# A change to a kernel

A Trainium2 kernel in Tile. Each change is traced through the code before it is run; then its result is given, and at the end why.

## The inputs

From the reference program:

~~~python
kernel_name = 'mk_seq_preln_d1_jaxref_r8_71c02e'
~~~

The reference program's inputs, by name, type and shape:

~~~text
L0_attn_x: float32 [2, 1024, 256]
L0_attn_q_kernel: float32 [256, 256]
L0_attn_k_kernel: float32 [256, 64]
L0_attn_v_kernel: float32 [256, 64]
L0_attn_out_kernel: float32 [256, 256]
L0_ffn_gate_w: float32 [60, 256]
L0_ffn_shared_gate_w: float32 [1, 256]
L0_ffn_w13: float32 [60, 352, 256]
L0_ffn_w2: float32 [60, 256, 176]
L0_ffn_se_gate_up_w: float32 [1408, 256]
L0_ffn_se_down_w: float32 [256, 704]
~~~

## The kernel

This version passes the check below. Parts that the changes do not touch are left out, as marked.

~~~python
from contextlib import ExitStack
import concourse.bass as bass
import concourse.tile as tile
from concourse import mybir
from concourse.masks import make_identity
from concourse._compat import with_exitstack
F32 = mybir.dt.float32
BF16 = mybir.dt.bfloat16
I32 = mybir.dt.int32
AF = mybir.ActivationFunctionType
ALU = mybir.AluOpType
AX = mybir.AxisListType
PSUM = bass.MemoryType.PSUM
P = 128
B, T, C = 2, 1024, 256
NT = B * T // P
TPB = T // P
NH, NKV, H = 16, 4, 16
G = NH // NKV
CC = C // P
QB = 512
NQ = T // QB
E, I = 60, 176
ISH = 704
NC2 = -(-ISH // P)
TOPK = 4
IB = I - P
W1C = 2 * P + 64 + IB
LN_EPS = 1e-5
RMS_EPS = 1e-6
FB = 512
RB = 4
CAPS = [208] * 6 + [192] * 4 + [176] * 8 + [160] * 10 + [144] * 8 + [128] * 24
CAP = max(CAPS)
SP = CAP // 2
ES = NT * P
OB = -(-(ES - min(CAPS)) // P)
SLT, TOK = C, C + TOPK
XA = 4
WA = 8
XR = C + 16
NEWTON = 3
PACE = mybir.DependencyInfo(mybir.DependencyClass.Sync, mybir.DependencyReason.SCHED_ONLY)
NONE = 1e6
# ... lines 45 to 60 left out
):
# ... lines 62 to 64 left out
    def pool(name, bufs, side="left", space=None):
        kw = {"side": side} if space is None else {"space": space}
        s = ExitStack()
        return s.enter_context(tc.tile_pool(name=name, bufs=bufs, reuse_waits="tile", **kw)), s
    const = ctx.enter_context(tc.tile_pool(name="const", bufs=1, side="left"))
    small = ctx.enter_context(tc.tile_pool(name="small", bufs=4, side="left"))
    wpool = ctx.enter_context(tc.tile_pool(name="wpool", bufs=WA, side="left"))
    acc = const.tile([P, NT, C], F32, name="acc")
    ident = const.tile([P, P], F32, name="ident")
    wgate_sb = const.tile([P, CC, E + 1], F32, name="wgate_sb")
    dram = ctx.enter_context(tc.tile_pool(name="dram", bufs=1, space=bass.MemoryType.DRAM))
    xg = dram.tile([E * ES + 2 * P, XR], F32, name="xg")
    yt = dram.tile([TOPK * NT * P, C], F32, name="yt")
    def row_stats(src, mv, i):
        st = small.tile([P, nc.vector.BN_STATS_DIM], F32, tag="st", name=f"st{i}")
        nc.vector.bn_stats(st, src)
        nc.vector.bn_aggr(mv, st)
    def rsqrt_of(dst, v):
        dims = list(v.shape)
        kind = "".join(str(n) for n in dims[1:])
        y = small.tile(dims, F32, tag=f"rs_y{kind}", name="rs_y")
        t = small.tile(dims, F32, tag=f"rs_t{kind}", name="rs_t")
# ... lines 87 to 95 left out
    share = const.tile([P, P], F32, name="share")
    nc.gpsimd.memset(share, 1.0 / C)
    tables = const.tile([P, 1], F32, name="tables")
    nc.scalar.activation(tables, share[:, 0:1], AF.Exp)
    make_identity(nc, ident)
    ends_of, ends_s = pool("ends", 1, "right")
    att, att_s = pool("att", 1, "right")
    pj, pj_s = pool("pj", 2, "right")
    xT_sb = pj.tile([P, CC, NT * P], F32, name="xT_sb", bufs=1)
    wqkv_sb = pj.tile([P, CC, NH * H + 2 * NKV * H], F32, name="wqkv_sb", bufs=1)
# ... lines 106 to 110 left out
    rope_sb = pj.tile([P, TPB, 2 * H], F32, name="rope_sb", bufs=1)
    nc.scalar.dma_start(rope_sb, rope)
    odd_sb = const.tile([P, 1], I32, name="odd_sb")
    nc.sync.dma_start(odd_sb, odd)
    wout_sb = ends_of.tile([P, G // 2, C], F32, name="wout_sb")
    nc.sync.dma_start(wout_sb, wout)
    nc.sync.dma_start(wgate_sb, wgate.rearrange("(c p) n -> p c n", p=P))
    tri_sb = const.tile([P, P], F32, name="tri_sb")
    nc.sync.dma_start(tri_sb, tri)
    for a, b in ((RB, TPB), (TPB, NT)):
        nc.sync.dma_start(
            xT_sb[:, :, a * P : b * P], xtr[:, a * P : b * P].rearrange("(c p) n -> p c n", p=P)
        )
        nc.sync.dma_start(acc[:, a:b, :], xt[:, a:b, :])
    kpad = [pj.tile([P, RB, H + NKV * 2 * H], F32, name=f"kpad{i}", bufs=1) for i in range(2)]
    vaug = att.tile([P, NT, NKV, 3 * H], F32, name="vaug")
# ... lines 127 to 129 left out
    void = pj.tile([SP, 2, XR], F32, name="void", bufs=1)
# ... lines 131 to 135 left out
    zero = pj.tile([P, 2, C], F32, name="zero", bufs=1)
# ... lines 137 to 140 left out
    base = const.tile([P, E], F32, name="base")
    slotid = const.tile([P, E, 2], F32, name="slotid")
    keyrow = const.tile([P, E], F32, name="keyrow")
    keycol = const.tile([E, 1], F32, name="keycol")
    down = const.tile([E, E], F32, name="down")
    expno = const.tile([E, P], F32, name="expno")
    slot1 = const.tile([P, 1], F32, name="slot1")
    rowno = const.tile([P, OB], F32, name="rowno")
    kplace = const.tile([P, TOPK], F32, name="kplace")
    tokno = const.tile([P, NT], F32, name="tokno")
# ... lines 151 to 168 left out
    tri_b = const.tile([P, P], BF16, name="tri_b")
    nc.gpsimd.tensor_copy(tri_b, tri_sb)
    ones_b = const.tile([P, P], BF16, name="ones_b")
    nc.gpsimd.memset(ones_b, 1.0)
    ones_f = const.tile([E, P], F32, name="ones_f")
    nc.gpsimd.memset(ones_f, 1.0)
    pad = const.tile([P, RB, 8 - TOPK], F32, name="pad")
    for f in range(8 - TOPK):
        nc.gpsimd.memset(pad[:, :, f : f + 1], -1.0 - f)
    took = const.tile([P, NT, E], BF16, name="took")
    before = const.tile([P, NT + 1, E], BF16, name="before")
    nc.gpsimd.memset(before[:, 0, :], 0.0)
    mv2 = const.tile([P, NT, 2], F32, name="mv2")
    rstd2 = const.tile([P, NT], F32, name="rstd2")
    sg = const.tile([P, NT], F32, name="sg")
    wk = const.tile([P, NT, TOPK], F32, name="wk")
    cnt = const.tile([P, E], F32, name="cnt")
    nblk = const.tile([1, E + 1], I32, name="nblk")
    over = const.tile([P, E], F32, name="over")
    cap0 = const.tile([1, E], I32, name="cap0")
    start = const.tile([P, E], F32, name="start")
    byrank = const.tile([1, E], I32, name="byrank")
    mv = const.tile([P, NT, 2], F32, name="mv")
    ss = const.tile([P, 3, NT], F32, name="ss")
    rqk = const.tile([P, 3, NT], F32, name="rqk")
    qk0, qk0_s = pool("qk0", 1, "left")
    qT = [(qk0, att)[b].tile([P, G // 2, T], F32, name=f"qT{b}") for b in range(B)]
    kT = [(qk0, att)[b].tile([P, 2, T], F32, name=f"kT{b}") for b in range(B)]
# ... lines 197 to 199 left out
    def bank(n, name):
        return ps_misc.tile([P, n], F32, tag="misc", name=name)
    def any_bank(n, name):
        return ps_sc.tile([P, 2 * QB], F32, tag="sc", name=name)[:, 0:n]
    def warm(n):
        to = bank(P, "warm")
        for _ in range(n):
            nc.tensor.matmul(to, lhsT=ident, rhs=ident, start=True, stop=True)
    def center(a, b):
        mean = any_bank(b - a, f"wmean{a}")
        for c in range(CC):
            nc.tensor.matmul(
                mean, lhsT=share, rhs=wqkv_sb[:, c, a:b], start=c == 0, stop=c == CC - 1
            )
        nc.vector.tensor_tensor(
            wqkv_sb[:, :, a:b],
            wqkv_sb[:, :, a:b],
            mean[:, None, :].to_broadcast([P, CC, b - a]),
            ALU.subtract,
        )
    HH = H // 2
    TURNS = ((0, HH, H), (HH, 0, H + HH))
    def project_to(to, i, c0, n):
        for c in range(CC):
            nc.tensor.matmul(
                to,
                lhsT=xT_sb[:, c, i * P : (i + 1) * P],
                rhs=wqkv_sb[:, c, c0 : c0 + n],
                start=c == 0,
                stop=c == CC - 1,
            )
    def variance(tiles):
        for i in tiles:
            row_stats(acc[:, i, :], mv[:, i, :], i)
        of = slice(tiles[0], tiles[-1] + 1)
        nc.vector.tensor_scalar_add(ss[:, 2, of], mv[:, of, 1], LN_EPS)
    def norm(tiles, a, n):
        of = slice(tiles[0], tiles[-1] + 1)
        v = small.tile([P, 3, RB], F32, tag="ms", name=f"ms{tiles[0]}_{a}")[:, 0:n]
        for s in range(n):
            if a + s == 2:
                nc.vector.tensor_copy(v[:, s], ss[:, 2, of])
            else:
                nc.vector.scalar_tensor_tensor(
                    v[:, s],
                    ss[:, 2, of],
                    (RMS_EPS, H * RMS_EPS)[a + s],
                    ss[:, a + s, of],
                    ALU.mult,
                    ALU.add,
                )
        rsqrt_of(rqk[:, a : a + n, of], v)
    def rope_of(tiles):
        return rope_sb[:, tiles[0] % TPB : tiles[0] % TPB + len(tiles), :]
    def key_tiles(n):
        kv = pj.tile([P, RB, 2, NKV, H], F32, tag="kv", bufs=1, name=f"kv{n}")
        k1 = pj.tile([P, RB, NKV, H], F32, tag="k1", bufs=1, name=f"k1_{n}")
        k2 = pj.tile([P, RB, NKV, H], F32, tag="k2", bufs=1, name=f"k2_{n}")
        return kv, k1, k2
    def turn_keys(tiles, uk, k1, k2):
        pos = rope_of(tiles)
        nc.vector.tensor_tensor(
            k1, uk, pos[:, :, None, 0:H].to_broadcast([P, RB, NKV, H]), ALU.mult
        )
        for to, fr, s0 in TURNS:
            nc.vector.tensor_tensor(
                k2[:, :, :, to : to + HH],
                uk[:, :, :, fr : fr + HH],
                pos[:, :, None, s0 : s0 + HH].to_broadcast([P, RB, NKV, HH]),
                ALU.mult,
            )
        pad = kpad[tiles[0] // RB % 2][:, :, H:].rearrange("p t (g w) -> p t g w", g=NKV)
        nc.vector.tensor_add(pad[:, :, :, 0:H], k1, k2)
    def values(tiles, kv):
        for k, i in enumerate(tiles):
            nc.vector.tensor_scalar_mul(
                vaug[:, i].rearrange("p g (w h) -> p g w h", w=3)[:, :, 0:3:2, :],
                kv[:, k, 1][:, :, None, :].to_broadcast([P, NKV, 2, H]),
                rqk[:, 2, i : i + 1],
            )
    def keys(tiles, jj, bank, copy):
        tp = bank(RB * P, f"ktp{tiles[0]}_{jj}").rearrange("p (t n) -> p t n", t=RB)
        for k in range(RB):
            nc.tensor.transpose(
                tp[:, k, :], kpad[tiles[0] // RB % 2][:, k, H - H * jj :][:, 0:P], ident
            )
        c0 = tiles[0] % TPB * P
        copy(
            kT[tiles[0] // TPB][:, jj, c0 : c0 + RB * P], tp.rearrange("p t n -> p (t n)")
        )
    def queries(i, n, q, bank, copy):
        tp = bank(n * (G // 2) * P, f"qtp{i}").rearrange("p (j t n) -> p j t n", j=G // 2, t=n)
        for t in range(n):
            for jp in range(G // 2):
                nc.tensor.transpose(tp[:, jp, t, :], q[:, t, jp * P : (jp + 1) * P], ident)
        c0 = i % TPB * P
        copy(
            qT[i // TPB][:, :, c0 : c0 + n * P], tp.rearrange("p j t n -> p j (t n)")
        )
    def heads(u):
        return u.rearrange("p t (n h) -> p t n h", h=H)
    def project_first():
        tiles = range(RB)
        pos = rope_of(tiles)
        two = [P, 2, NH, H]
        pq = {}
        for k in range(0, RB, 2):
            pq[k] = any_bank(2 * NH * H, f"pq{k}").rearrange("p (t n) -> p t n", t=2)
            for t in range(2):
                project_to(pq[k][:, t], k + t, 0, NH * H)
        variance(tiles)
        t2 = pj.tile([P, RB, NH * H], F32, tag="t2", bufs=1, name="t2_0")
        for k in range(0, RB, 2):
            for t in range(2):
                sq = pj.tile([P, NH * H], F32, tag="sq", bufs=1, name=f"sq{k + t}")
                nc.scalar.activation(
                    sq,
                    pq[k][:, t],
                    AF.Square,
                    scale=(NH * H) ** -0.5,
                    accum_out=ss[:, 0, k + t : k + t + 1],
                )
            of_k = pos[:, k : k + 2]
            q1 = pj.tile([P, 2, NH * H], F32, tag="q1", name=f"q1_{k}")
            nc.vector.tensor_tensor(
                heads(q1), heads(pq[k]), of_k[:, :, None, 0:H].to_broadcast(two), ALU.mult
            )
            for to, fr, s0 in TURNS:
                nc.vector.tensor_tensor(
                    heads(t2[:, k : k + 2])[:, :, :, to : to + HH],
                    heads(pq[k])[:, :, :, fr : fr + HH],
                    of_k[:, :, None, s0 : s0 + HH].to_broadcast([P, 2, NH, HH]),
                    ALU.mult,
                )
            (nc.vector if k else nc.gpsimd).tensor_tensor(
                t2[:, k : k + 2], q1, t2[:, k : k + 2], ALU.add
            )
        pk = any_bank(RB * 2 * NKV * H, "pk0").rearrange("p (t n) -> p t n", t=RB)
        for k in tiles:
            project_to(pk[:, k], k, NH * H, 2 * NKV * H)
        kv, k1, k2 = key_tiles(0)
        nc.scalar.copy(kv.rearrange("p t w g h -> p t (w g h)"), pk)
        for k in tiles:
            sq = pj.tile([P, NKV * H], F32, tag="sqk1", bufs=1, name=f"sqk{k}")
            nc.scalar.activation(
                sq,
                kv[:, k, 0].rearrange("p g h -> p (g h)"),
                AF.Square,
                scale=NKV**-0.5,
                accum_out=ss[:, 1, k : k + 1],
            )
        warm(11)
        turn_keys(tiles, kv[:, :, 0], k1, k2)
        keys(tiles, 0, any_bank, nc.scalar.copy)
        keys(tiles, 1, any_bank, nc.scalar.copy)
        warm(7)
        norm(tiles, 0, 3)
        for k in tiles:
            r = rqk[:, 0, k : k + 1]
            if k < 2:
                nc.vector.tensor_scalar_mul(t2[:, k], t2[:, k], r)
            else:
                nc.scalar.activation(t2[:, k], t2[:, k], AF.Copy, scale=r)
        for k in tiles:
            queries(k, 1, t2[:, k : k + 1], any_bank, (nc.vector.tensor_copy, nc.scalar.copy)[k % 2])
        values(tiles, kv)
    def project(tiles):
        copy = nc.vector.tensor_copy
        set_ = tiles[0] // RB
        of = slice(tiles[0], tiles[-1] + 1)
        b = tiles[0] // TPB
        if b == 1:
            for k in range(0, RB, 2):
                variance(tiles[k : k + 2])
                yield
        pk = bank(RB * 2 * NKV * H, f"pk{set_}").rearrange("p (t n) -> p t n", t=RB)
        for k, i in enumerate(tiles):
            project_to(pk[:, k], i, NH * H, 2 * NKV * H)
        kv, k1, k2 = key_tiles(set_)
        copy(kv.rearrange("p t w g h -> p t (w g h)"), pk)
        uk = kv[:, :, 0]
        of_k = uk.rearrange("p t g h -> p t (g h)")
        def square_keys():
            sq = pj.tile([P, RB, NKV * H], F32, tag="sqk", bufs=1, name=f"sqk{set_}")
            nc.vector.scalar_tensor_tensor(sq, of_k, 1.0 / NKV, of_k, ALU.mult, ALU.mult)
            nc.vector.tensor_reduce(ss[:, 1, of], sq, AX.X, ALU.add)
        if b == 0:
            turn_keys(tiles, uk, k1, k2)
            square_keys()
            variance(tiles)
        else:
            square_keys()
            yield
            norm(tiles, 1, 2)
            yield
            values(tiles, kv)
            nc.vector.tensor_tensor(
                of_k, of_k, rqk[:, 1, of, None].to_broadcast([P, RB, NKV * H]), ALU.mult
            )
            yield
            turn_keys(tiles, uk, k1, k2)
        yield
        for jj in range(2):
            keys(tiles, jj, bank, copy)
            if b == 0 and jj == 0:
                norm(tiles, 1, 2)
                values(tiles, kv)
            yield
        u = pj.tile([P, RB, NH * H], F32, tag="u", bufs=1, name=f"u{set_}")
        t2 = pj.tile([P, RB, NH * H], F32, tag="t2", bufs=1, name=f"t2_{set_}")
        pos = rope_of(tiles)
        for k in range(0, RB, 2):
            pq = bank(2 * NH * H, f"pq{tiles[k]}").rearrange("p (t n) -> p t n", t=2)
            for t in range(2):
                project_to(pq[:, t], tiles[k + t], 0, NH * H)
            copy(u[:, k : k + 2], pq)
            for t in (k, k + 1):
                sq = pj.tile([P, NH * H], F32, tag="sq", bufs=1, name=f"sq{tiles[t]}")
                nc.vector.scalar_tensor_tensor(
                    sq,
                    u[:, t],
                    1.0 / (NH * H),
                    u[:, t],
                    ALU.mult,
                    ALU.mult,
                    accum_out=ss[:, 0, tiles[t] : tiles[t] + 1],
                )
            for to, fr, s0 in TURNS:
                for t in (k, k + 1):
                    nc.gpsimd.tensor_tensor(
                        heads(t2[:, t : t + 1])[:, 0, :, to : to + HH],
                        heads(u[:, t : t + 1])[:, 0, :, fr : fr + HH],
                        pos[:, t, None, s0 : s0 + HH].to_broadcast([P, NH, HH]),
                        ALU.mult,
                    )
            yield
        norm(tiles, 0, 1)
        yield
        for k in range(0, RB, 2):
            for t in (k, k + 1):
                i = tiles[t]
                rq = rqk[:, 0, i : i + 1]
                q1 = pj.tile([P, 2, NH * H], F32, tag="q1", name=f"q1_{i}")[:, 0]
                q1 = q1.rearrange("p (n h) -> p n h", h=H)
                nc.vector.scalar_tensor_tensor(
                    q1,
                    heads(u[:, t : t + 1])[:, 0],
                    rq,
                    pos[:, t, None, 0:H].to_broadcast([P, NH, H]),
                    ALU.mult,
                    ALU.mult,
# ... lines 451 to 455 left out
            yield
            queries(tiles[k], 2, t2[:, k : k + 2], bank, copy)
            yield
    def scores(b, qb, jp, jj, s):
        t0, s0 = qb * QB, s * P
        scs = []
        for half in range(2):
            sc = ps_sc.tile([P, 2, QB], F32, tag="sc", name="sc")
            scs.append(sc)
            for gg in range(2):
                r = 32 * (2 * half + gg)
                nc.tensor.matmul(
                    sc[:, gg, :],
                    lhsT=kT[b][r : r + 32, jj, s0 : s0 + P],
                    rhs=qT[b][r : r + 32, jp, t0 : t0 + QB],
                    start=True,
                    stop=True,
                )
        es = []
        exps.clear()
        i = b * TPB + s
        for sc in scs:
            ex = att.tile([P, 2, QB], F32, tag="ex", bufs=4, name="ex")
            exps.append(
                nc.scalar.activation(ex, sc, AF.Exp, scale=rqk[:, 1, i : i + 1] if b == 0 else 1.0)
            )
            es.append(ex)
        return es
    SWAP = [(m + H) % 32 for m in range(32)]
    slow = []
    later = []
    exps = []
    weighs = []
    num = den = None
    def group_end(av, encT, jp, jj):
        nonlocal num, den
        if jj == 0:
            num = ends_of.tile([P, QB], F32, tag="num", bufs=2, name="num")
            den = ends_of.tile([P, QB], F32, tag="den", bufs=2, name="den")
            nc.vector.tensor_copy(num, av)
            slow.append(lambda d=den, n=num: nc.vector.stream_shuffle(d, n, SWAP))
            return
        while slow:
            slow.pop(0)()
        n, d = num, den
        den2 = ends_of.tile([P, QB], F32, tag="den2", bufs=1, name="den2")
        nc.vector.copy_predicated(n, odd_sb.to_broadcast([P, QB]), av)
        nc.vector.stream_shuffle(den2, av, SWAP)
        slow.append(lambda: nc.vector.copy_predicated(d, odd_sb.to_broadcast([P, QB]), den2))
        for c in range(0, QB, P):
            slow.append(lambda c=c: nc.vector.reciprocal(d[:, c : c + P], d[:, c : c + P]))
            if c // P % 2:
                h = slice(c - P, c + P)
                slow.append(lambda h=h: nc.vector.tensor_mul(encT[:, jp, h], n[:, h], d[:, h]))
    def out_step(i, t, encT):
        def step():
            po = bank(2 * C, f"po{i}").rearrange("p (t c) -> p t c", t=2)
            for k in range(2):
                for jp in range(G // 2):
                    nc.tensor.matmul(
                        po[:, k, :],
                        lhsT=encT[:, jp, (t + k) * P : (t + k + 1) * P],
                        rhs=wout_sb[:, jp, :],
                        start=jp == 0,
                        stop=jp == G // 2 - 1,
                    )
            nc.vector.tensor_add(acc[:, i : i + 2, :], po, acc[:, i : i + 2, :])
        return step
    scatters = []
    def route(n, tiles, gap, copy):
        nt = len(tiles)
        of_n = slice(tiles[0], tiles[-1] + 1)
        def rtile(tag, width, bufs=2):
            return rw.tile([P, RB, width], F32, tag=tag, bufs=bufs, name=f"{tag}{n}")[:, 0:nt, :]
        for k, i in enumerate(tiles):
            row_stats(acc[:, i, :], mv2[:, i, :], i)
            if k % 2:
                yield
        v = small.tile([P, nt], F32, tag="var2", name=f"var2_{n}")
# ... lines 535 to 551 left out
        for k in range(0, nt, 2):
            tp = bank(2 * CC * P, f"tp2_{tiles[k]}").rearrange("p (c t n) -> p c t n", c=CC, t=2)
            for t in range(2):
                for c in range(CC):
                    nc.tensor.transpose(
                        tp[:, c, t, :], xs[:, tiles[k + t], c * P : (c + 1) * P], ident
                    )
            copy(
                x2T[:, :, tiles[k] * P : (tiles[k] + 2) * P],
                tp.rearrange("p c t n -> p c (t n)"),
            )
            yield
        lp = bank(nt * 64, f"lg{n}").rearrange("p (t e) -> p t e", t=nt)
        for t, i in enumerate(tiles):
            for c in range(CC):
                nc.tensor.matmul(
# ... lines 568 to 574 left out
        nmx = small.tile([P, RB], F32, tag="nmx", name=f"nmx{n}")[:, 0:nt]
        nc.vector.tensor_reduce(nmx, lg[:, :, 0:E], AX.X, ALU.max)
        ex = rtile("rex", E)
        nc.vector.tensor_tensor(
            ex, lg[:, :, 0:E], nmx[:, :, None].to_broadcast([P, nt, E]), ALU.subtract
        )
        nc.scalar.activation(ex, ex, AF.Exp)
# ... lines 582 to 585 left out
        sm = small.tile([P, RB], F32, tag="sm", name=f"sm{n}")[:, 0:nt]
        nc.vector.tensor_reduce(sm, ex, AX.X, ALU.add)
        nc.vector.reciprocal(sm, sm)
        pr = rtile("pr", E + 4)
        nc.vector.tensor_mul(pr[:, :, 0:E], ex, sm[:, :, None].to_broadcast([P, nt, E]))
        nc.gpsimd.tensor_copy(pr[:, :, E : E + 4], pad[:, 0:nt, :])
        yield
# ... lines 593 to 609 left out
        yield
        pos = bank(nt * 64, f"pos{n}").rearrange("p (t e) -> p t e", t=nt)
        for t, i in enumerate(tiles):
            nc.tensor.matmul(
                pos[:, t, 0:E], lhsT=tri_b, rhs=took[:, i, :], start=True, stop=False
# ... lines 615 to 619 left out
        nc.vector.tensor_tensor(
            slot, pos[:, :, 0:E], base[:, None, :].to_broadcast([P, nt, E]), ALU.add
        )
        nc.vector.tensor_mul(slot, slot, mk)
        yield
        at = rtile("at", 8, 3)
        for t, i in enumerate(tiles):
            nc.vector.max(at[:, t, :], slot[:, t, :])
        a4 = at[:, :, 0:TOPK]
# ... lines 629 to 631 left out
        def send(t, k, behind_of):
            i = tiles[t]
            at_ = const.tile([P, 1], I32, name=f"idx{i}_{k}")
# ... lines 635 to 637 left out
            if behind_of is not None:
                tc.add_manual_dep(a.ins, behind_of.ins.name, PACE, reason="scatters by turns")
            s = nc.gpsimd.indirect_dma_start(
                out=xg[:, :],
                out_offset=bass.IndirectOffsetOnAxis(ap=at_, axis=0),
                in_=xs[:, i, :],
                in_offset=None,
                bounds_check=E * ES - 1,
                oob_is_err=False,
# ... lines 647 to 649 left out
            tc.add_to_no_dep_group("scatter", s.ins)
            scatters.append(s)
        for t in range(nt):
            for k in range(TOPK):
                later.append(lambda behind_of=None, t=t, k=k: send(t, k, behind_of))
        def weigh(t, i):
            hit = rw.tile([P, E], F32, tag="hit", name=f"hit{n}")
            for k in range(TOPK):
                nc.vector.scalar_tensor_tensor(
                    hit,
                    slot[:, t, :],
                    at[:, t, k : k + 1],
                    cw[:, t, :],
                    ALU.is_equal,
                    ALU.mult,
                    accum_out=wk[:, i, k : k + 1],
                )
        for t, i in enumerate(tiles):
            weighs.append(lambda t=t, i=i: weigh(t, i))
    key = {}
    def count(bank):
        tot = bank(E + 1, "tot")
        nc.tensor.matmul(
            tot[:, 0:E], lhsT=ones_b, rhs=before[:, NT, :], start=True, stop=True
# ... lines 674 to 686 left out
        ahead_of = rk.tile([E, E], F32, name="ahead_of")
        nc.vector.tensor_scalar(ahead_of, keyrow[0:E, :], keycol, 1.0, ALU.is_lt, ALU.mult)
        behind_it = rk.tile([E, 1], F32, name="behind_it")
        nc.vector.tensor_reduce(behind_it, ahead_of, AX.X, ALU.add)
        has = rk.tile([E, E], F32, name="has")
        nc.vector.tensor_scalar(has, down, behind_it, 1.0, ALU.is_equal, ALU.mult)
        key["ahead_of"], key["has"] = ahead_of, has
    def ranks(bank):
        who = bank(2 * E, "who")
        nc.tensor.matmul(who[:, 0:E], lhsT=expno, rhs=key["has"], start=True, stop=True)
        nc.tensor.matmul(
# ... lines 698 to 700 left out
        rank = rk.tile([P, E], F32, name="rank")
# ... lines 702 to 712 left out
        caps = rk.tile([P, E], F32, name="caps")
        nc.vector.memset(caps, float(min(CAPS)))
        for r in range(1, E):
            if CAPS[r] < CAPS[r - 1]:
                step = rk.tile([P, E], F32, name=f"step{r}")
# ... lines 718 to 725 left out
        more = rk.tile([1, E, OB], F32, name="more_b")
        nc.vector.tensor_tensor(
            more,
            over[0:1, :, None].to_broadcast([1, E, OB]),
            rowno[0:1, None, :].to_broadcast([1, E, OB]),
            ALU.is_gt,
        )
        blks = rk.tile([1, E + 1], F32, name="blks")
# ... lines 734 to 737 left out
    def shared(blocks, sw, ps_sg, ps_so):
        def ups(n, hs):
            for m in range(NC2):
                last = m == NC2 - 1
                ps = []
                for part in range(1 if last else 2):
                    p = ps_sg.tile([P, FB], F32, tag=f"sg{part}", name=f"sg{n}_{m}_{part}")
                    c0 = (2 * m + part) * P
                    for c in range(CC):
# ... lines 747 to 752 left out
                        )
                    ps.append(p)
                    if part == 0:
                        r = 64 if last else P
# ... lines 757 to 762 left out
        def downs(n, hs):
            for t in range(FB // P):
                i = n * (FB // P) + t
                po = ps_so.tile([P, C], F32, tag="so", name=f"so{i}")
                for m in range(NC2):
# ... lines 768 to 773 left out
                    )
                added.append(
                    nc.vector.scalar_tensor_tensor(
                        acc[:, i, :], po, sg[:, i : i + 1], acc[:, i, :], ALU.mult, ALU.add
                    )
                )
                yield
        ahead = None
        for n in blocks:
            hs = sw.tile([P, NC2, FB], F32, tag="hs", name=f"hs{n}")
            nc.gpsimd.memset(hs[64:P, NC2 - 1, :], 0.0)
            yield from ups(n, hs)
            if ahead is not None:
                yield from downs(*ahead)
            ahead = (n, hs)
        yield from downs(*ahead)
    def up(xT, w, h, n, ps_gu, name):
        ab = ps_gu.tile([P, 2, P * 2], F32, tag="gua", name=f"gua{name}")
        ps = {"ga": ab[:, 0, :], "ua": ab[:, 1, :]}
        ps["gub"] = ps_gu.tile([P, P * 2], F32, tag="gub", name=f"gub{name}")
# ... lines 794 to 807 left out
    def send_back(y, at):
        s = nc.gpsimd.indirect_dma_start(
            out=yt[:, :],
            out_offset=bass.IndirectOffsetOnAxis(ap=at, axis=0),
            in_=y,
            in_offset=None,
            bounds_check=TOPK * NT * P - 1,
            oob_is_err=False,
# ... lines 816 to 818 left out
        tc.add_to_no_dep_group("back", s.ins)
        scattered.append(s)
    def place(dst, rows, me):
        n = rows.shape[0]
        k0 = small.tile([n, 1], F32, tag="k0", name="k0")
        hit = small.tile([n, TOPK], F32, tag="wh", name="wh")
        nc.vector.scalar_tensor_tensor(
            hit, rows[:, SLT : SLT + TOPK], me, kplace[0:n, :], ALU.is_equal, ALU.mult,
            accum_out=k0,
        )
        nc.vector.tensor_add(dst, k0, rows[:, TOK : TOK + 1])
# ... lines 830 to 838 left out
    def expert_at(r):
        if r not in nos:
            nos[r] = nc.values_load(
                byrank[0:1, r : r + 1],
                engines=(mybir.EngineType.SP,),
                min_val=0,
                max_val=E - 1,
            )
        return nos[r]
    def bring(k):
        no = expert_at(turn_of[k])
        w = wpool.tile([P, CC * W1C + 2 * C], F32, tag="w", name=f"w{k}")
        nc.sync.dma_start(w, wexp[bass.ds(no, 1)].rearrange("o p c -> p (o c)"))
        ws.append(w)
    order = [
        (b, qb, jp, jj, s)
        for b in range(B)
        for qb in range(NQ)
        for jp in range(G // 2)
        for jj in range(2)
        for s in range(TPB)
    ]
    with tc.manual_schedule(engines={mybir.EngineType.PE}), ExitStack() as both:
        both.enter_context(
            tc.manual_schedule(
                engines={mybir.EngineType.Activation, mybir.EngineType.DVE, mybir.EngineType.Pool}
            )
        )
        warm(5)
        center(0, NH * H)
        center(NH * H, 3 * P)
        project_first()
        late = project(range(RB, TPB))
        R = len(order)
        RQ = R // (B * NQ)
        behind = [(0, late)]
        for k in (2, 3):
            behind.append((0, project(range(k * RB, (k + 1) * RB))))
        ends = []
        def fill(r):
            if ends and ends[0][0] <= r:
                ends.pop(0)[1]()
                return
            while behind and behind[0][0] <= r:
                try:
                    next(behind[0][1])
                    return
                except StopIteration:
                    behind.pop(0)
        encT = av = None
        ahead = scores(*order[0])
        for r, (b, qb, jp, jj, s) in enumerate(order):
            if r == R // B:
                for _, steps in behind:
                    assert next(steps, R) == R
                behind.clear()
                pj_s.close()
                qk0_s.close()
                fc, fc_s = pool("fc", 1, "left")
                xs = fc.tile([P, NT, XR], F32, name="xs")
                nc.gpsimd.memset(xs[:, :, C:XR], 0.0)
                x2T = fc.tile([P, CC, NT * P], F32, name="x2T")
                ws1_sb = fc.tile([P, CC, 2 * ISH], F32, name="ws1_sb")
                nc.sync.dma_start(ws1_sb, ws1.rearrange("(c p) n -> p c n", p=P))
                ws2_sb = fc.tile([P, NC2, C], F32, name="ws2_sb")
                nc.sync.dma_start(ws2_sb, ws2.rearrange("(c p) n -> p c n", p=P))
                rw, rw_s = pool("rw", 2, "left")
                for n in range(B * NQ - 1):
                    tiles = range(n * RB, (n + 1) * RB)
                    behind.append(
                        ((n + 1) * RQ + 8, route(n, tiles, 3, nc.vector.tensor_copy))
                    )
            es = ahead
            if r + 1 < R:
                ahead = scores(*order[r + 1])
            if r != 1 and s < TPB - 1:
                fill(r)
            if jp == 0 and jj == 0 and s == 0:
                encT = ends_of.tile(
                    [P, G // 2, QB], F32, tag="encT", bufs=1, name=f"encT{b}_{qb}"
                )
            if s == 0:
                av = ps_av.tile([P, QB], F32, tag="av", name=f"av{b}_{qb}_{jp}_{jj}")
            for g in range(NKV):
                nc.tensor.matmul(
                    av[32 * g : 32 * g + 32, :],
                    lhsT=vaug[:, b * TPB + s, g, H * jj : H * jj + 32],
                    rhs=es[g // 2][:, g % 2, :],
                    start=s == 0,
                    stop=s == TPB - 1,
                )
            if s == TPB - 1:
                group_end(av, encT, jp, jj)
                if jp == 1 and jj == 1:
                    for t in range(0, QB // P, 2):
                        i = (b * T + qb * QB) // P + t
                        ends.append((r + 9 if r + 1 < R else R + 2 + t, out_step(i, t, encT)))
            elif slow:
                slow.pop(0)()
            elif weighs:
                weighs.pop(0)()
            if later:
                later.pop(0)(exps[-1])
        for piece in slow:
            piece()
        slow.clear()
        ps_av_s.close()
        ps_sc_s.close()
# ... lines 947 to 949 left out
        def bank(n, name):
            turns[0] += 1
            of = (ps_misc, ps_m2)[turns[0] % 2]
            return of.tile([P, n], F32, tag="misc", name=name)
# ... lines 954 to 957 left out
        rest = [
            route(NT // RB - 1 + k, range(NT - RB + k * h, NT - RB + (k + 1) * h), 1, nc.scalar.copy)
            for k in range(2)
        ]
# ... lines 962 to 965 left out
        def order_experts():
            count(bank)
            yield
            steps = ranks(bank)
            next(steps)
            for k in range(WA):
                bring(k)
            yield
            yield from steps
# ... lines 975 to 979 left out
        half = len(blocks) // 2
        for r, _ in enumerate(shared(blocks[:half], sw, ps_sg, ps_so)):
            if ends:
                fill(R + r)
            for k, steps in enumerate(rest):
                if r >= 3 + 3 * k and next(steps, R) == R:
                    went[k] = True
            if all(went):
                next(ranked, None)
            for _ in range(1 if r < 2 * (2 * NC2 - 1) else 2):
                if later or weighs and r >= 12:
                    (later or weighs).pop(0)()
        assert not ends and all(went) and next(ranked, R) == R
        for piece in later + weighs:
            piece()
        sp_s.close()
        both.close()
        rk_s.close()
        for s in (ps_so_s, ps_sg_s, ps_m2_s, ps_misc_s, sw_s, rw_s, ends_s):
            s.close()
        eh, eh_s = pool("eh", 1, "right")
        hbuf = [eh.tile([P, 2, CAP], F32, name=f"hbuf{i}") for i in range(3)]
# ... lines 1002 to 1007 left out
        def tile_of(cap):
            return (cap // 2, 2) if cap > P else (cap, 1)
        def rows_of(r):
            rows, n = tile_of(CAPS[r])
            no = expert_at(r)
            xe = ew.tile([P, 2, XR], F32, tag="xe", bufs=XA + 3, name=f"xe{r}")[0:rows, 0:n, :]
            nc.sync.dma_start(
                xe, xg[bass.ds(no * ES, CAPS[r]), :].rearrange("(t p) c -> p t c", p=rows)
            )
            return xe
        def turned(r, xe):
            rows, n = tile_of(CAPS[r])
            tp = ps_x.tile([P, CC, CAP], F32, tag="tpe", name=f"tpe{r}")[:, :, 0 : CAPS[r]]
# ... lines 1021 to 1027 left out
            xT = ew.tile([P, CC, CAP], F32, tag="xT", name=f"xT{r}")[:, :, 0 : CAPS[r]]
            nc.vector.tensor_copy(xT, tp)
            return xT
        def second(r, w, h, xe):
            rows, n = tile_of(CAPS[r])
            dst = ew.tile([P, 2], I32, tag="dst", name=f"dst{r}")[0:rows, :]
            for t in range(n):
                place(dst[:, t : t + 1], xe[:, t, :], slotid[0:rows, r, t : t + 1])
            po = ps_y.tile([P, 2, C], F32, tag="ye", name=f"ye{r}")[0:rows, 0:n, :]
            ys = ew.tile([P, 2, C], F32, tag="ys", name=f"ys{r}")[0:rows, 0:n, :]
            for t in range(n):
                for k in range(2):
# ... lines 1040 to 1045 left out
                    )
            nc.scalar.copy(ys, po)
            for t in range(n):
                send_back(ys[:, t, :], dst[:, t : t + 1])
        with tc.manual_schedule(
            engines={mybir.EngineType.Activation, mybir.EngineType.DVE, mybir.EngineType.SP}
        ):
# ... lines 1053 to 1058 left out
            xTs[1] = turned(turn_of[1], xes[1])
            ahead = None
            for k, r in enumerate(turn_of):
                h = hbuf[k % 3]
                up(xTs.pop(k), ws[k], h, CAPS[r], ps_gu, f"{r}")
                last = (r, ws[k], h, xes.pop(k))
                if k + 2 < E:
                    xTs[k + 2] = turned(turn_of[k + 2], xes[k + 2])
                if ahead is not None:
                    second(*ahead)
                ahead = last
                if k + XA < E:
                    xes[k + XA] = rows_of(turn_of[k + XA])
                if 1 <= k and WA + k - 1 < E:
                    bring(WA + k - 1)
            second(*ahead)
    def over_block(e, j, c0, w):
        r0 = nc.snap(e * ES + c0 + j * P)
        xo = ew.tile([P, XR], F32, tag="xo", bufs=1, name="xo")
        nc.sync.dma_start(xo, xg[bass.ds(r0, P), :])
        ok = small.tile([P, 1], I32, tag="ok", name="ok")
        nc.vector.tensor_tensor(ok, rowno[:, bass.ds(j, 1)], over[:, bass.ds(e, 1)], ALU.is_lt)
        xz = ew.tile([P, XR], F32, tag="xz", bufs=1, name="xz")
        nc.gpsimd.memset(xz, 0.0)
        nc.gpsimd.memset(xz[:, TOK : TOK + 1], NONE)
        nc.vector.copy_predicated(xz, ok.to_broadcast([P, XR]), xo)
        me = small.tile([P, 1], F32, tag="me", name="me")
        nc.vector.tensor_add(me, rowno[:, bass.ds(j, 1)], start[:, bass.ds(e, 1)])
        dst = ew.tile([P, 1], I32, tag="dst", name="dst_o")
        place(dst, xz, me)
        tp = ps_x.tile([P, CC, P], F32, tag="tpe", name="tpe_o")
        for c in range(CC):
            nc.tensor.transpose(tp[:, c, :], xz[:, c * P : (c + 1) * P], ident)
        xT = ew.tile([P, CC, P], F32, tag="xT", name="xT_o")
        nc.scalar.copy(xT, tp)
        h = hbuf[0]
        up(xT, w, h, P, ps_gu, "_o")
        po = ps_y.tile([P, C], F32, tag="ye", name="ye_o")
# ... lines 1097 to 1104 left out
        ys = ew.tile([P, C], F32, tag="ys", name="ys_o")
# ... lines 1106 to 1108 left out
    with tc.If(most > 0):
        with tc.For_i(0, E) as e:
            n_e = nc.values_load(nblk[0:1, bass.ds(e, 1)], min_val=0, max_val=OB)
            with tc.If(n_e > 0):
                w = wpool.tile([P, CC * W1C + 2 * C], F32, tag="w", name="w_o")
# ... lines 1114 to 1125 left out
    def gather(i):
        got = gw.tile([P, TOPK, C], F32, tag="got", name=f"got{i}")
        rows = yt.rearrange("(k n p) c -> n p k c", k=TOPK, p=P)
        nc.sync.dma_start(got, rows[i])
        for k in range(TOPK):
            nc.vector.scalar_tensor_tensor(
                acc[:, i, :], got[:, k, :], wk[:, i, k : k + 1], acc[:, i, :], ALU.mult, ALU.add
            )
    with tc.manual_schedule(engines={mybir.EngineType.PE, mybir.EngineType.DVE}):
        todo = list(range(NT))
        for r, _ in enumerate(shared(blocks[half:], sw, ps_sg, ps_so)):
            if r >= 4 and todo and r % 3 != 2:
                i = todo.pop(0)
                gather(i)
                if i < TPB and i % 2:
                    nc.scalar.dma_start(ot[:, i - 1 : i + 1, :], acc[:, i - 1 : i + 1, :])
        for i in todo:
            gather(i)
    for i in range(TPB, NT):
        nc.sync.dma_start(ot[:, i, :], acc[:, i, :])
    for s in (ps_so_s, ps_sg_s, sw_s, gw_s, fc_s):
        s.close()
def _laid_out(inputs):
# ... lines 1149 to 1171 left out
    inv_freq = np.float32(1.0) / np.float32(10000.0) ** fraction
    angle = np.arange(T, dtype=np.float32)[:, None] * inv_freq[None, :]
    sin, cos = np.sin(angle), np.cos(angle)
    rope = np.concatenate([cos, cos, -sin, sin], 1).astype(np.float32)
    q = a["q_kernel"].reshape(C, NKV, G // 2, 2 * H).transpose(0, 2, 1, 3).reshape(C, NH * H)
    wout = a["out_kernel"].reshape(NKV, G // 2, 2 * H, C).transpose(0, 2, 1, 3)
    return {
        "x": a["x"],
        "xtr": a["x"].reshape(B * T, C).T,
# ... lines 1181 to 1185 left out
        "ws2": ws2,
        "rope": rope.reshape(TPB, P, 2 * H).transpose(1, 0, 2),
        "odd": (np.arange(P) // H % 2).astype(np.int32)[:, None],
        "tri": np.triu(np.ones((P, P), np.float32), 1),
    }
def kernel(**inputs):
# ... lines 1192 to 1196 left out
    for name, a in _laid_out(inputs).items():
        a = np.ascontiguousarray(a)
        arrays[f"in_{name}_dram"] = a
        args.append(
            nc.dram_tensor(
# ... lines 1202 to 1204 left out
    args.append(nc.dram_tensor("out_0_dram", (B, T, C), F32, kind="ExternalOutput").ap())
    with tile.TileContext(nc) as tc:
        attention_moe_kernel(tc, *args)
    r = run_bass_kernel_spmd(nc, [arrays], core_ids=[0])
    return r.results[0]["out_0_dram"]
~~~

## The check

Each version is built for the chip and then run in the instruction-level simulator with its race detector on. The run must end, and the outputs must be finite and agree with the reference within bounds. A version can fail by a data race, a semaphore race, a deadlock, NaN or inf, wrong values, a read of memory that it has not written, or a refusal by the build. The simulator fills memory that was never written with NaN and refuses most reads of bytes that still belong to an earlier tile. Tile gives a tile its slot at its first write; tiles of one tag take their slots in the order in which the code first writes them, while other ready work may be reordered; a deadlock over slots is found when the kernel is built.

## Change 1, to the kernel above

~~~diff
--- before.py
+++ after.py
@@ -252,10 +252,9 @@
     def rope_of(tiles):
         return rope_sb[:, tiles[0] % TPB : tiles[0] % TPB + len(tiles), :]
     def key_tiles(n):
-        kv = pj.tile([P, RB, 2, NKV, H], F32, tag="kv", bufs=1, name=f"kv{n}")
         k1 = pj.tile([P, RB, NKV, H], F32, tag="k1", bufs=1, name=f"k1_{n}")
         k2 = pj.tile([P, RB, NKV, H], F32, tag="k2", bufs=1, name=f"k2_{n}")
-        return kv, k1, k2
+        return k1, k2
     def turn_keys(tiles, uk, k1, k2):
         pos = rope_of(tiles)
         nc.vector.tensor_tensor(
@@ -337,7 +336,8 @@
         pk = any_bank(RB * 2 * NKV * H, "pk0").rearrange("p (t n) -> p t n", t=RB)
         for k in tiles:
             project_to(pk[:, k], k, NH * H, 2 * NKV * H)
-        kv, k1, k2 = key_tiles(0)
+        kv = pj.tile([P, RB, 2, NKV, H], F32, tag="kv", name="kv0")
+        k1, k2 = key_tiles(0)
         nc.scalar.copy(kv.rearrange("p t w g h -> p t (w g h)"), pk)
         for k in tiles:
             sq = pj.tile([P, NKV * H], F32, tag="sqk1", bufs=1, name=f"sqk{k}")
@@ -348,11 +348,23 @@
                 scale=NKV**-0.5,
                 accum_out=ss[:, 1, k : k + 1],
             )
-        warm(11)
-        turn_keys(tiles, kv[:, :, 0], k1, k2)
-        keys(tiles, 0, any_bank, nc.scalar.copy)
-        keys(tiles, 1, any_bank, nc.scalar.copy)
-        warm(7)
+        ahead = range(RB, TPB)
+        pk = bank(RB * 2 * NKV * H, "pk1").rearrange("p (t n) -> p t n", t=RB)
+        for k, i in enumerate(ahead):
+            project_to(pk[:, k], i, NH * H, 2 * NKV * H)
+        kv_a = pj.tile([P, RB, 2, NKV, H], F32, tag="kv", name="kv1")
+        nc.scalar.copy(kv_a.rearrange("p t w g h -> p t (w g h)"), pk)
+        u_a = pj.tile([P, RB, NH * H], F32, tag="u", bufs=1, name="u1")
+        pq_a = {}
+        for k, to in ((0, any_bank), (2, bank)):
+            pq_a[k] = to(2 * NH * H, f"pq{RB + k}").rearrange("p (t n) -> p t n", t=2)
+            for t in range(2):
+                project_to(pq_a[k][:, t], ahead[k + t], 0, NH * H)
+            if k == 0:
+                nc.scalar.copy(u_a[:, 0:2], pq_a[0])
+                turn_keys(tiles, kv[:, :, 0], k1, k2)
+                keys(tiles, 0, any_bank, nc.scalar.copy)
+                keys(tiles, 1, any_bank, nc.scalar.copy)
         norm(tiles, 0, 3)
         for k in tiles:
             r = rqk[:, 0, k : k + 1]
@@ -362,8 +374,10 @@
                 nc.scalar.activation(t2[:, k], t2[:, k], AF.Copy, scale=r)
         for k in tiles:
             queries(k, 1, t2[:, k : k + 1], any_bank, (nc.vector.tensor_copy, nc.scalar.copy)[k % 2])
+        nc.scalar.copy(u_a[:, 2:4], pq_a[2])
         values(tiles, kv)
-    def project(tiles):
+        return kv_a, u_a
+    def project(tiles, kv=None, u=None):
         copy = nc.vector.tensor_copy
         set_ = tiles[0] // RB
         of = slice(tiles[0], tiles[-1] + 1)
@@ -372,11 +386,13 @@
             for k in range(0, RB, 2):
                 variance(tiles[k : k + 2])
                 yield
-        pk = bank(RB * 2 * NKV * H, f"pk{set_}").rearrange("p (t n) -> p t n", t=RB)
-        for k, i in enumerate(tiles):
-            project_to(pk[:, k], i, NH * H, 2 * NKV * H)
-        kv, k1, k2 = key_tiles(set_)
-        copy(kv.rearrange("p t w g h -> p t (w g h)"), pk)
+        if kv is None:
+            pk = bank(RB * 2 * NKV * H, f"pk{set_}").rearrange("p (t n) -> p t n", t=RB)
+            for k, i in enumerate(tiles):
+                project_to(pk[:, k], i, NH * H, 2 * NKV * H)
+            kv = pj.tile([P, RB, 2, NKV, H], F32, tag="kv", name=f"kv{set_}")
+            copy(kv.rearrange("p t w g h -> p t (w g h)"), pk)
+        k1, k2 = key_tiles(set_)
         uk = kv[:, :, 0]
         of_k = uk.rearrange("p t g h -> p t (g h)")
         def square_keys():
@@ -405,14 +421,17 @@
                 norm(tiles, 1, 2)
                 values(tiles, kv)
             yield
-        u = pj.tile([P, RB, NH * H], F32, tag="u", bufs=1, name=f"u{set_}")
+        made = u is not None
+        if not made:
+            u = pj.tile([P, RB, NH * H], F32, tag="u", bufs=1, name=f"u{set_}")
         t2 = pj.tile([P, RB, NH * H], F32, tag="t2", bufs=1, name=f"t2_{set_}")
         pos = rope_of(tiles)
         for k in range(0, RB, 2):
-            pq = bank(2 * NH * H, f"pq{tiles[k]}").rearrange("p (t n) -> p t n", t=2)
-            for t in range(2):
-                project_to(pq[:, t], tiles[k + t], 0, NH * H)
-            copy(u[:, k : k + 2], pq)
+            if not made:
+                pq = bank(2 * NH * H, f"pq{tiles[k]}").rearrange("p (t n) -> p t n", t=2)
+                for t in range(2):
+                    project_to(pq[:, t], tiles[k + t], 0, NH * H)
+                copy(u[:, k : k + 2], pq)
             for t in (k, k + 1):
                 sq = pj.tile([P, NH * H], F32, tag="sq", bufs=1, name=f"sq{tiles[t]}")
                 nc.vector.scalar_tensor_tensor(
@@ -498,9 +517,13 @@
         while slow:
             slow.pop(0)()
         n, d = num, den
+        both = ends_of.tile([P, QB], F32, tag="both", bufs=1, name="both")
         den2 = ends_of.tile([P, QB], F32, tag="den2", bufs=1, name="den2")
-        nc.vector.copy_predicated(n, odd_sb.to_broadcast([P, QB]), av)
-        nc.vector.stream_shuffle(den2, av, SWAP)
+        nc.vector.tensor_copy(both, av)
+        slow.append(
+            lambda: nc.vector.copy_predicated(n, odd_sb.to_broadcast([P, QB]), both)
+        )
+        slow.append(lambda: nc.vector.stream_shuffle(den2, both, SWAP))
         slow.append(lambda: nc.vector.copy_predicated(d, odd_sb.to_broadcast([P, QB]), den2))
         for c in range(0, QB, P):
             slow.append(lambda c=c: nc.vector.reciprocal(d[:, c : c + P], d[:, c : c + P]))
@@ -867,8 +890,7 @@
         warm(5)
         center(0, NH * H)
         center(NH * H, 3 * P)
-        project_first()
-        late = project(range(RB, TPB))
+        late = project(range(RB, TPB), *project_first())
         R = len(order)
         RQ = R // (B * NQ)
         behind = [(0, late)]
~~~

### Trace

1. Hunks in order.
- `key_tiles` no longer makes `kv`. Tag "kv" in `pj` loses `bufs=1` and takes the pool's default of 2.
- `project_first` makes `kv0`. It drops `warm(11)` and `warm(7)`, and projects tiles 4..7 early into `pk1` (misc), `pq4` (sc) and `pq6` (misc). These are copied on ScalarE to `kv_a` and `u_a`, which are returned.
- `project` accepts `kv` and `u`, and skips the projections when they are given.
- `group_end` copies `av` to a new SBUF tile `both`. The predicated copy and the shuffle become queued pieces of `slow`.
- The call site becomes `project(range(RB, TPB), *project_first())`.

2. Space: one more "kv" buffer is 4\*2\*4\*16\*4 = 2048 bytes per partition, and `both` is 512\*4 = 2048. The total cannot be formed, because pools and tiles on left-out lines belong to it; the growth is small.

3. Slots of "kv". `kv0` is last read by `values(tiles, kv)` at the end of `project_first`. `kv1` is written before that and needs the second slot, which the default of 2 gives. `kv2` takes `kv0`'s slot in set 2, long after `values`. The order of first writes is kv0, kv1, kv2, kv3, so no slot is needed before its last reader has been issued.

4. Slot of "u": `u1` is first written in `project_first` and last read in the late generator. `u2` comes only when that generator is exhausted, since `fill` takes `behind[0]` until StopIteration. Tag "t2": `t2_0` is read by `queries(k, 1, ...)` inside `project_first`, and `t2_1` is first written later. Both close.

5. Could PSUM slots block the new order? The number of buffers of `ps_sc` and `ps_misc` is on left-out lines. On the printed lines, `pk1` is copied out by `nc.scalar.copy(kv_a...)` before `pq6` is projected. `pq4` is copied out at `k == 0` before the key transposes ask for sc banks. `pq6` stays in misc until `nc.scalar.copy(u_a[:, 2:4], pq_a[2])`, and nothing between asks for a misc bank, since `keys` and `queries` get `any_bank`. No request waits on a reader issued behind it on the same queue. Each output is 512 fp32, and the Trainium skill puts one bank at 2 KiB, so the shapes fit one bank.

6. Does the late generator still keep time? For b == 0 its first yields are unchanged: turned keys, then `keys` jj=0 with `norm` and `values`, then jj=1. `fill(0)` and `fill(2)` give the first two steps; `scores(*order[4])` is issued at r = 3 and needs `kT` of tiles 4..7 for jj=0. That was issued at r = 2. It holds.

7. `u_a` and `kv_a` are written whole: `u_a[:, 0:2]` and `u_a[:, 2:4]`, and all of `kv_a`. The returned pair lands in `kv, u` in that order. The removed warm-ups wrote only a scratch bank that nothing read.

8. `group_end`: are the captured names right? `n`, `d`, `both` and `den2` are locals of that call, and `both` shadows the outer ExitStack only inside the function. `both` is written by `tensor_copy` before either queued piece reads it. The next jj=1 call flushes `slow` before writing `both` again. VectorE may read PSUM and write SBUF, so the copy is legal.

9. The number of pieces. Before: one predicated copy, four reciprocals and two multiplies, 7 in all. Now it is 9, in the order pred(n), shuffle, pred(d), rec0, rec1, mul0, rec2, rec3, mul1. Here mul0 writes `encT[:, jp, 0:256]` and mul1 writes `encT[:, jp, 256:512]`.

10. How many pops come before the reader? Until the next jj=1 end only `elif slow: slow.pop(0)()` pops, and only when s is not 7. R = 128. The first block (b=0, qb=0) ends at r = 31, with jp=1, jj=1, s=7. There `ends` receives (40, t=0) and (40, t=2). Trips r = 32..38 have s = 0..6 and make 7 pops: pred(n) at 32, shuffle 33, pred(d) 34, rec0 35, rec1 36, mul0 37, rec2 38. Left over: rec3 and mul1.

11. Does r = 39 flush them? It has s=7 with jj=0, and that branch of `group_end` appends a shuffle and returns before `while slow`. The `elif slow` is not reached. So `slow` is rec3, mul1, shuffle.

12. At r = 40 (s=0) `fill(r)` runs before the pop. `ends[0][0] <= r` holds, so out_step t=0 runs, reading `encT[:, jp, 0:256]` for jp 0 and 1. For jp=1 that was written by mul0 at 37. Then the pop issues rec3.

13. At r = 41 (s=1) `fill(41)` runs first and takes (40, t=2). Its matmuls read `encT[:, jp, (t + k) * P : (t + k + 1) * P]`, columns 256..511, for jp = 0 and 1. For jp=1 the writer is mul1, popped only at the foot of r = 41, after `fill`. In traced order the read precedes the write, and Tile derives dependencies from that order. It makes mul1 wait for the matmul, not the matmul for mul1. Nothing repairs this.

14. What lies in those bytes? This `encT` is the first of its tag, with `bufs=1` in `ends_of`. Only jp=0's multiplies (the last at r = 25) and mul0 of jp=1 wrote it. Columns 256..511 of jp=1 have no writer, and `ends_of` is among the first pools opened on the right, with no printed earlier owner. The PE reads unwritten SBUF, which the simulator holds as NaN; it would go through `po` into `acc[:, 2:4, :]`.

15. Is the old count safe by the same walk? With 7 pieces the last pops at r = 38, ahead of 40, so the deadline r + 9 had fitted exactly; the two extra pieces exceed it. The jp=0 group ends at r = 15, its mul1 is issued at r = 25, and its readers come at r = 40 and 41, so only jp=1 is late. Later blocks of the loop repeat the fault; the last flushes through `for piece in slow`.

16. Weighing: the early projection traces clean on the printed lines. The queue in `group_end` is overrun on every schedule, because the order is fixed when the code is traced. The version is expected to fail at the second `out_step` of the first block, by reading the unwritten half of `encT[:, 1, :]`. NaN in the outputs would be the consequence of that read.

Verdict before the run: it reads memory that it has not written, or goes out of bounds (chance of passing: 4 in 100).

### Result

The version read memory that it had not written, or went out of bounds.

~~~text
RuntimeError: Attempt to read data for sbuf tensor encT0_0_476 (id: 89) accessed memory that's uninitialized
~~~

## Trying a fix

Steps 10 to 13 found it: `encT0_0` in the message is the first block's `encT`, and its unwritten bytes are columns 256 to 511 of jp=1. The nine pieces must leave `slow` within seven trips; moving the readers instead would let `route` overtake them at r = 72.

~~~diff
--- before.py
+++ after.py
@@ -958,4 +958,6 @@
             elif slow:
                 slow.pop(0)()
+                if len(slow) > 5:
+                    slow.pop(0)()
             elif weighs:
                 weighs.pop(0)()
~~~

Nine pieces now shrink to 7 at s=0, 5 at s=1 and 0 at s=6, so mul1 is traced at r = 38, before both readers. A lone shuffle never meets the test. Piece order, `fill` turns and the trips left to `weighs` stay as before the change. No tile or byte is added. The remaining risk is a second fault in the early projection, hidden by this one. Chance of passing: 88 in 100.

The patched version passed the check.

The pass confirms that mul1 is now traced before its reader; the patched version was not run on a chip. The patch cures the fault and keeps the change, giving up one piece per trip at s=0 and s=1. The words "must leave `slow` within seven trips" are too strict: the pop at r = 40 also comes before `fill(41)`, so eight pops precede the reader of mul1, and one extra pop would have been enough. "would let `route` overtake them at r = 72" guesses at left-out lines: it hangs on how many yields the first `route` has. Moving `r + 9` and `(n + 1) * RQ + 8` later together is another possible place, which was not tried. The early projection was not tested alone.

## Why change 1 failed

The deciding rule comes from the code's loop and from Tile: dependencies follow traced order, so a read traced ahead of its writer gets no wait for it. Before the change seven pieces met seven popping trips, and the last multiply was traced ahead of both `out_step` calls. That the refused instruction is the matmul is likely, since the message names only the tensor.

A chip would be harmed too: the order is fixed in the program, so the matmul would use whatever bytes stand there, and `acc` would be wrong (not run).

The trace in hindsight. The forecast was right, and steps 10 to 13 decided it. Step 15 is false in "the deadline r + 9 had fitted exactly": columns 256..511 are read only at r = 41, and the pop at r = 40 comes before that, so seven pieces left room for one more. By that count eight pieces fit and nine do not. The result stopped at the read, so the NaN in `acc` of step 14 was never reached. The pass of the patched version settles the open doubts of steps 2 and 5, space and left-out buffer counts, because its early projection and `both` are the same.

To carry over. When work is split into more pieces of a queue drained one per trip, count the trips that really pop and compare the last piece with the trip where its reader is traced, including which of `fill` and the pop comes first.
